# A change to a kernel

A Trainium2 kernel in Tile for eight cores. Each change is traced through the code before it is run; then its result is given, and at the end why.

## The inputs

From the reference program:

~~~python
kernel_name = 'mk_adj_preln_d4_adj_r2_0491ed'
~~~

The reference program's inputs, by name, type and shape, before any split over the cores:

~~~text
x: bfloat16 [64, 128, 128]
adj: bfloat16 [64, 128, 128]
L0_gnn_W: bfloat16 [128, 128]
L0_gnn_b: bfloat16 [128]
L1_gnn_W1: bfloat16 [128, 64]
L1_gnn_b1: bfloat16 [128]
L1_gnn_W2: bfloat16 [128, 128]
L1_gnn_b2: bfloat16 [128]
L1_gnn_Wa: bfloat16 [128, 128]
L1_gnn_Wd1: bfloat16 [128, 128]
L1_gnn_bd1: bfloat16 [128]
L1_gnn_Wd2: bfloat16 [128, 128]
L1_gnn_bd2: bfloat16 [128]
L2_gnn_W1: bfloat16 [128, 128]
L2_gnn_b1: bfloat16 [128]
L2_gnn_W2: bfloat16 [128, 128]
L2_gnn_b2: bfloat16 [128]
L2_gnn_W_ih: bfloat16 [384, 128]
L2_gnn_W_hh: bfloat16 [384, 128]
L2_gnn_b_ih: bfloat16 [384]
L2_gnn_b_hh: bfloat16 [384]
L3_gnn_W: bfloat16 [256, 128]
L3_gnn_b: bfloat16 [128]
~~~

## The kernel

This version passes the check below.

~~~python
import math
import numpy as np
import concourse.bass as bass
import concourse.tile as tile
from concourse import mybir
BF = mybir.dt.bfloat16
F32 = mybir.dt.float32
ALU = mybir.AluOpType
ACTF = mybir.ActivationFunctionType
AX = mybir.AxisListType
G = 8
HG = 4
N = 128
CAPS = [128] * 6 + [122, 112, 98, 82, 64, 48, 36, 26, 18, 18, 8, 8] + [4] * 8
OFFS = [sum(CAPS[:k]) for k in range(len(CAPS) + 1)]
S = OFFS[-1]
CH = [(0, 4), (4, 8), (8, len(CAPS))]
LN2 = math.log(2.0)
def input_shard_spec():
    sh = (("core_a", "core_b", "hbm"), None, None)
    return {"x": sh, "adj": sh}
def runs_of_equal_caps(k0, k1):
    k = k0
    while k < k1:
        e = k
        while e < k1 and CAPS[e] == CAPS[k]:
            e += 1
        yield k, e
        k = e
def kernel(tc, ins, outs):
    nc = tc.nc
    out = outs[0]
    from contextlib import ExitStack
    with tc.block(schedule_with_timeline_sim=True), ExitStack() as es:
        cp = es.enter_context(tc.sbuf_pool(name="const", bufs=1))
        sp = es.enter_context(tc.sbuf_pool(name="main", bufs=1))
        wp = es.enter_context(tc.sbuf_pool(name="work", bufs=2))
        wl = es.enter_context(tc.sbuf_pool(name="loop", bufs=3))
        pc = es.enter_context(tc.psum_pool(name="pc", bufs=1))
        cur = [0]
        def view(t, shape):
            flat = t[:, 0, :] if len(t.shape) == 3 else t[:, :]
            n = int(np.prod(shape[1:]))
            names = " ".join("abc"[:len(shape) - 1])
            return flat[0:shape[0], 0:n].rearrange(f"p ({names}) -> p {names}", **{"abc"[i]: shape[i + 1] for i in range(len(shape) - 1)}) \
                if len(shape) > 2 else flat[0:shape[0], 0:n]
        def wide(dt=F32):
            return pc.tile([N, 2, 512] if dt is F32 else [N, 2, 1024], dt, tag="W", name="pcw", bufs=3)
        def psum(shape, dt=F32, w=False):
            if w or cur[0] == "W":
                return view(wide(dt), shape)
            return view(pc.tile([N, 512] if dt is F32 else [N, 1024], dt, tag=f"c{cur[0]}", name="pcc"), shape)
        def short(n=HG):
            return wp.tile([N, HG, N], BF, tag="short", name="short", bufs=20)[:, 0:n, :]
        last, free_tables = [], []
        def table(ins):
            if last and not free_tables:
                tc.add_manual_dep(ins.ins, last[-1].ins.name,
                                  mybir.DependencyInfo(mybir.DependencyClass.NoSync, mybir.DependencyReason.DATA), reason="table order")
            last.append(ins)
        V, A, P, T = nc.vector, nc.scalar, nc.gpsimd, nc.tensor
        an = [sp.tile([N, HG, N], BF, name=f"an{h}") for h in range(2)]
        xn = [sp.tile([N, HG, N], BF, name=f"xn{h}") for h in range(2)]
        for h in range(2):
            nc.sync.dma_start(out=an[h][:], in_=ins["adj"][h * HG:(h + 1) * HG].rearrange("b i j -> i b j"))
        for h in range(2):
            nc.scalar.dma_start(out=xn[h][:], in_=ins["x"][h * HG:(h + 1) * HG].rearrange("b i j -> i b j"))
        wn = cp.tile([N, 13, N], BF, name="wn")
        w0 = cp.tile([N, N], BF, name="w0")
        br = cp.tile([14, N], BF, name="br")
        w3 = cp.tile([N, 2, N], BF, name="w3")
        def load_bias(nm, row, r):
            nc.gpsimd.dma_start(out=br[row:row + r, :], in_=ins[nm][:].rearrange("(a f) -> a f", a=r))
        iof = cp.tile([N, N], F32, name="iof")
        iop = cp.tile([N, 1], F32, name="iop")
        nc.gpsimd.iota(iof[:], pattern=[[1, N]], base=0, channel_multiplier=0, allow_small_or_imprecise_dtypes=True)
        nc.gpsimd.iota(iop[:], pattern=[[0, 1]], base=0, channel_multiplier=1, allow_small_or_imprecise_dtypes=True)
        nc.sync.dma_start(out=wn[:, 0, 0:64], in_=ins["L1_gnn_W1"][:])
        nc.sync.dma_start(out=wn[:, 1, :], in_=ins["L1_gnn_W2"][:])
        nc.sync.dma_start(out=w0[:], in_=ins["L0_gnn_W"][:])
        for k, nm in enumerate(("L0_gnn_b", "L1_gnn_b1", "L1_gnn_b2", "L1_gnn_bd1", "L1_gnn_bd2", "L2_gnn_b1", "L2_gnn_b2")):
            load_bias(nm, k, 1)
        load_bias("L2_gnn_b_ih", 7, 3)
        load_bias("L2_gnn_b_hh", 10, 3)
        load_bias("L3_gnn_b", 13, 1)
        for k, nm in enumerate(("L1_gnn_Wa", "L1_gnn_Wd1", "L1_gnn_Wd2", "L2_gnn_W1", "L2_gnn_W2")):
            nc.sync.dma_start(out=wn[:, 2 + k, :], in_=ins[nm][:])
        nc.sync.dma_start(out=wn[:, 7:10, :], in_=ins["L2_gnn_W_ih"][:].rearrange("(a o) h -> o a h", a=3))
        nc.sync.dma_start(out=wn[:, 10:13, :], in_=ins["L2_gnn_W_hh"][:].rearrange("(a o) h -> o a h", a=3))
        nc.sync.dma_start(out=w3[:], in_=ins["L3_gnn_W"][:].rearrange("(a d) o -> d a o", a=2))
        ident = cp.tile([N, N], BF, name="ident")
        upper = cp.tile([N, N], BF, name="upper")
        ones = cp.tile([N, N], BF, name="ones")
        iob = cp.tile([N, N], BF, name="iob")
        tie = cp.tile([1, HG, N], BF, name="tie")
        tiec = cp.tile([N, 1], F32, name="tiec")
        db = cp.tile([N, 1], F32, name="db")
        mh = cp.tile([N, G], F32, name="mh")
        def constants():
            V.memset(ones[:], 1.0)
            V.memset(mh[:], -0.5)
            V.tensor_copy(out=iob[:], in_=iof[:])
            V.tensor_scalar(out=ident[:], in0=iob[:], scalar1=iop[:], scalar2=None, op0=ALU.is_equal)
            V.tensor_scalar(out=upper[:], in0=iob[:], scalar1=iop[:], scalar2=None, op0=ALU.is_ge)
            for b in range(HG):
                V.tensor_scalar(out=tie[0:1, b, :], in0=iof[0:1, :], scalar1=-1.0 / 256, scalar2=None, op0=ALU.mult)
            V.tensor_scalar(out=tiec[:], in0=iop[:], scalar1=-1.0 / 256, scalar2=None, op0=ALU.mult)
            V.tensor_scalar(out=db[0:64], in0=iop[0:64], scalar1=-math.sqrt(0.5), scalar2=None, op0=ALU.mult)
            V.tensor_scalar(out=db[64:128], in0=iop[64:128], scalar1=64.0, scalar2=-math.sqrt(0.5), op0=ALU.subtract, op1=ALU.mult)
        at, perm, permT, dn, oh, ohe, oha = [], [], [], [], [], [], []
        dks, rks = [], []
        def structure(h):
            w = h == 0
            mn = wp.tile([N, HG, N], BF, name="mn")
            dk = sp.tile([N, HG], F32, name=f"dk{h}")
            dks.append(dk)
            for b in range(HG):
                V.tensor_scalar(out=mn[:, b, :], in0=an[h][:, b, :], scalar1=0.0, scalar2=None, op0=ALU.not_equal, op1=ALU.add,
                                accum_out=dk[:, b:b + 1])
            key = wp.tile([N, HG], F32, name="key")
            V.tensor_scalar(out=key[:], in0=dk[:], scalar1=tiec[:], scalar2=None, op0=ALU.add)
            dkb = wp.tile([N, HG], BF, name="dkb")
            V.tensor_copy(out=dkb[:], in_=dk[:])
            dg = wp.tile([N, HG], F32, name="dg")
            junka = wp.tile([N, N], BF, name="junka")
            for b in range(HG):
                A.activation(out=junka[:], in_=an[h][:, b, :], func=ACTF.Copy, accum_out=dg[:, b:b + 1])
            yield
            pk = psum([N, HG, N], F32, w)
            for b in range(HG):
                T.matmul(pk[:, b, :], lhsT=dkb[:, b:b + 1].broadcast_to([N, N]), rhs=ident[:], start=True, stop=False)
                T.matmul(pk[:, b, :], lhsT=ones[0:1, :], rhs=tie[:, b, :], start=False, stop=True)
            rk = sp.tile([N, HG], F32, name=f"rk{h}")
            rks.append(rk)
            junk = wp.tile([N, N], BF, name="junk")
            pm = sp.tile([N, HG, N], BF, name=f"pm{h}")
            for b in range(HG):
                V.tensor_scalar(out=junk[:], in0=pk[:, b, :], scalar1=key[:, b:b + 1], scalar2=None, op0=ALU.is_gt,
                                op1=ALU.add, accum_out=rk[:, b:b + 1])
                V.tensor_scalar(out=pm[:, b, :], in0=iob[:], scalar1=rk[:, b:b + 1], scalar2=None, op0=ALU.is_equal)
            perm.append(pm)
            dge = wp.tile([N, HG], F32, name="dge")
            P.tensor_scalar(out=dge[:], in0=dg[:], scalar1=1e-8, scalar2=None, op0=ALU.add)
            d = sp.tile([N, HG], F32, name=f"dn{h}")
            P.tensor_tensor(out=d[:], in0=dge[:], in1=mh[:, 0:HG], op=ALU.pow)
            dn.append(d)
            yield
            p2 = psum([N, HG, N], F32, w)
            for b in range(HG):
                T.matmul(p2[:, b, :], lhsT=an[h][:, b, :], rhs=pm[:, b, :], start=True, stop=True)
            ap = wp.tile([N, HG, N], BF, name="ap")
            A.copy(out=ap[:], in_=p2[:])
            ap2 = wp.tile([N, HG, N], BF, name="ap2")
            A.activation(out=ap2[:], in_=p2[:], func=ACTF.Square)
            mp = wp.tile([N, HG, N], BF, name="mp")
            V.tensor_scalar(out=mp[:], in0=ap[:], scalar1=0.0, scalar2=None, op0=ALU.not_equal)
            yield
            pr = psum([N, HG, N], F32, w)
            T.matmul(pr[:], lhsT=upper[:], rhs=mp[:], start=True, stop=True)
            rm = wp.tile([N, HG, N], BF, name="rm")
            V.tensor_tensor(out=rm[:], in0=pr[:], in1=mp[:], op=ALU.mult)
            yield
            o = sp.tile([N, HG, S], BF, name=f"oh{h}")
            oe = sp.tile([N, HG, S], BF, name=f"oe{h}")
            oa = sp.tile([N, HG, S], BF, name=f"oa{h}")
            oh.append(o)
            ohe.append(oe)
            oha.append(oa)
            def times(fac, dst, eng, ka, kb, b0, b1):
                for k0, k1 in runs_of_equal_caps(ka, kb):
                    c, n = CAPS[k0], k1 - k0
                    eng.tensor_tensor(
                        out=dst[:, b0:b1, OFFS[k0]:OFFS[k1]].rearrange("p b (n c) -> p b n c", n=n),
                        in0=o[:, b0:b1, OFFS[k0]:OFFS[k1]].rearrange("p b (n c) -> p b n c", n=n),
                        in1=fac[:, b0:b1, 0:c].unsqueeze(2).broadcast_to([N, b1 - b0, n, c]), op=ALU.mult)
            for k0, k1 in CH:
                for k in range(k0, k1):
                    c = CAPS[k]
                    V.tensor_scalar(out=o[:, :, OFFS[k]:OFFS[k] + c], in0=rm[:, :, 0:c], scalar1=float(k + 1), scalar2=None,
                                    op0=ALU.is_equal)
                times(ap, oe, V, k0, k1, 0, HG)
                yield
                if h == 0 and k0 < CH[2][0]:
                    times(ap2, oa, P, k0, k1, 0, HG)
            p3 = psum([N, HG, N], BF, w)
            for b in range(HG):
                T.transpose(p3[:, b, :], pm[:, b, :], ident[:])
            t = sp.tile([N, HG, N], BF, name=f"pmT{h}")
            A.copy(out=t[:], in_=p3[:])
            permT.append(t)
            yield
            p1 = psum([N, HG, N], BF)
            for b in range(HG):
                T.transpose(p1[:, b, :], an[h][:, b, :], ident[:])
            t = sp.tile([N, HG, N], BF, name=f"at{h}")
            A.copy(out=t[:], in_=p1[:])
            at.append(t)
            yield
            def late():
                for k0, k1 in CH if h else CH[2:]:
                    times(ap2, oa, P, k0, k1, 0, HG)
                    yield
            squares[h] = late
        squares = {}
        def later(h):
            yield from squares[h]()
        wt = cp.tile([N, 13, N], BF, name="wt")
        bc = cp.tile([N, 14], F32, name="bc")
        rs2 = cp.tile([N, 1], F32, name="rs2")
        b2f = cp.tile([N, 1], F32, name="b2f")
        brz = cp.tile([N, 2], F32, name="brz")
        w3c = cp.tile([N, 2, N], BF, name="w3c")
        def weights_first():
            V.tensor_copy(out=wn[:, 0, 64:128], in_=wn[:, 0, 0:64])
            pw = psum([N, 2, N], BF)
            for k in range(2):
                T.transpose(pw[:, k, :], wn[:, k, :], ident[:])
            A.copy(out=wt[:, 0:2, :], in_=pw)
            pb = psum([N, 14], BF)
            T.transpose(pb, br[:], ident[0:14, 0:14])
            V.tensor_copy(out=bc[:], in_=pb)
            V.reduce_sum(out=rs2[:], in_=wn[:, 1, :], axis=AX.X)
            V.tensor_scalar(out=b2f[:], in0=rs2[:], scalar1=-LN2, scalar2=bc[:, 2:3], op0=ALU.mult, op1=ALU.add)
        def weights_rest():
            for k0, k1 in ((2, 7), (7, 13)):
                pw = psum([N, k1 - k0, N], BF)
                for k in range(k0, k1):
                    T.transpose(pw[:, k - k0, :], wn[:, k, :], ident[:])
                A.copy(out=wt[:, k0:k1, :], in_=pw)
            P.tensor_tensor(out=brz[:], in0=bc[:, 7:9], in1=bc[:, 10:12], op=ALU.add)
            P.tensor_tensor(out=w3c[:, 0, :], in0=w3[:, 0, :], in1=w3[:, 1, :], op=ALU.subtract)
            P.tensor_copy(out=w3c[:, 1, :], in_=w3[:, 1, :])
        def sel(k):
            return ident[0:14, k:k + 1].broadcast_to([14, N])
        def bias(out, k, n=HG, start=True):
            T.matmul(out, lhsT=sel(k), rhs=br[:, :].unsqueeze(1).broadcast_to([14, n, N]), start=start, stop=False)
        def stats(src, n):
            st = wp.tile([N, HG, 6], F32, name="st", bufs=4)
            mv = wp.tile([N, HG, 2], F32, name="mv", bufs=4)
            for b in range(n):
                V.bn_stats(out=st[:, b, :], in_=src[:, b, :])
            for b in range(n):
                V.bn_aggr(out=mv[:, b, :], in_=st[:, b, :])
            ve = wp.tile([N, HG], F32, name="ve", bufs=4)
            P.tensor_scalar(out=ve[:, 0:n], in0=mv[:, 0:n, 1], scalar1=1e-5, scalar2=None, op0=ALU.add)
            rs = wp.tile([N, HG], F32, name="rs", bufs=4)
            P.tensor_tensor(out=rs[:, 0:n], in0=ve[:, 0:n], in1=mh[:, 0:n], op=ALU.pow)
            return mv, rs
        def norm(src, n=HG):
            mv, rs = stats(src, n)
            y = short(n)
            for b in range(n):
                V.tensor_scalar(out=y[:, b, :], in0=src[:, b, :], scalar1=mv[:, b, 0:1], scalar2=rs[:, b:b + 1],
                                op0=ALU.subtract, op1=ALU.mult)
            return y
        def to_T(src, n=HG, keep=False):
            p = psum([N, n, N], BF)
            for b in range(n):
                T.transpose(p[:, b, :], src[:, b, :], ident[:])
            t = wp.tile([N, HG, N], BF, name="h2T", bufs=3)[:, 0:n, :] if keep else short(n)
            A.activation(out=t, in_=p[:], func=ACTF.Relu)
            return t
        x1 = []
        def layer0(h):
            dd = short()
            for b in range(HG):
                A.activation(out=dd[:, b, :], in_=ident[:], func=ACTF.Copy, scale=dn[h][:, b:b + 1])
            p = psum([N, HG, N])
            for b in range(HG):
                T.matmul(p[:, b, :], lhsT=an[h][:, b, :], rhs=dd[:, b, :], start=True, stop=True)
            ats = short()
            A.copy(out=ats, in_=p[:])
            yield
            mv, rs = stats(xn[h], HG)
            r2 = wp.tile([N, HG], F32, name="r2")
            P.tensor_tensor(out=r2[:], in0=rs[:], in1=dn[h][:], op=ALU.mult)
            r3 = wp.tile([N, HG], F32, name="r3")
            P.tensor_tensor(out=r3[:], in0=mv[:, :, 0], in1=r2[:], op=ALU.mult)
            nb = wp.tile([N, HG], F32, name="nb")
            P.tensor_scalar(out=nb[:], in0=r3[:], scalar1=-1.0, scalar2=None, op0=ALU.mult)
            hd = short()
            for b in range(HG):
                A.activation(out=hd[:, b, :], in_=xn[h][:, b, :], func=ACTF.Relu, scale=r2[:, b:b + 1], bias=nb[:, b:b + 1])
            yield
            p = psum([N, HG, N])
            for b in range(HG):
                T.matmul(p[:, b, :], lhsT=hd[:, b, :], rhs=ats[:, b, :], start=True, stop=True)
            sT = short()
            A.copy(out=sT, in_=p[:])
            yield
            po = psum([N, HG, N])
            T.matmul(po[:], lhsT=ident[:], rhs=xn[h][:], start=True, stop=False)
            bias(po[:], 0, start=False)
            for b in range(HG):
                T.matmul(po[:, b, :], lhsT=sT[:, b, :], rhs=w0[:], start=False, stop=(b == HG - 1))
            t = sp.tile([N, HG, N], BF, name=f"x1{h}")
            A.copy(out=t[:], in_=po[:])
            x1.append(t)
            yield
        gs = []
        def basis(h):
            for q in range(2):
                g = sp.tile([N, S], BF, name=f"g{h}{q}")
                pk = wp.tile([N, S], BF, name="packed")
                for part in (CH[0:2], CH[2:3]):
                    pe = wide()
                    s0 = OFFS[part[0][0]]
                    for ci, (k0, k1) in enumerate(part):
                        lo, hi = OFFS[k0], OFFS[k1]
                        for u in range(2):
                            T.matmul(pe[64 * u:64 * u + 64, ci, 0:hi - lo], lhsT=ones[:, 0:64], rhs=ohe[h][:, 2 * q + u, lo:hi],
                                     start=True, stop=True)
                    e0 = OFFS[part[-1][1]]
                    flat = pe[:].rearrange("p a c -> p (a c)")[:, 0:e0 - s0]
                    table(A.activation(out=g[:, s0:e0], in_=flat, func=ACTF.Derivative_Erf, bias=db[:], scale=math.sqrt(0.5) * 63.0 / 5.0))
                    if h == 0:
                        A.copy(out=pk[:, s0:e0], in_=flat)
                    else:
                        V.tensor_copy(out=pk[:, s0:e0], in_=flat)
                    yield
                for u in range(2):
                    for v in range(2):
                        nc.sync.dma_start(out=ohe[h][64 * v:64 * v + 64, 2 * q + u, :], in_=pk[64 * u:64 * u + 64, :])
                gs.append(g)
        rfs = []
        def layer1_pre(h):
            y = norm(x1[h])
            yield
            h1T = to_T(y)
            yield
            p = psum([N, HG, N])
            for b in range(HG):
                T.matmul(p[:, b, :], lhsT=h1T[:, b, :], rhs=wt[:, 2, :], start=True, stop=True)
            rf = short()
            A.copy(out=rf[:], in_=p[:])
            rfs.append(rf)
            yield
        def layer1(h):
            rf = rfs[h]
            acc = psum([N, HG, N])
            items = [(q, k0, k1) for q in range(2) for k0, k1 in CH]
            hs, msgs = {}, {}
            for i in range(len(items) + 2):
                if i < len(items):
                    q, k0, k1 = items[i]
                    lo, hi = OFFS[k0], OFFS[k1]
                    w = hi - lo
                    g = gs[2 * h + q]
                    p1 = wide()
                    for u in range(2):
                        T.matmul(p1[:, u, 0:w], lhsT=wt[64 * u:64 * u + 64, 0, :], rhs=g[64 * u:64 * u + 64, lo:hi], start=True, stop=True)
                    hh = wl.tile([N, 2, 512], BF, name="hh")
                    table(A.activation(out=hh[:, :, 0:w], in_=p1[:, :, 0:w], func=ACTF.Softplus, bias=bc[:, 1:2], scale=math.sqrt(math.pi) / 2))
                    p3 = wide()
                    for u in range(2):
                        T.matmul(p3[:, u, 0:w], lhsT=rf[:, 2 * q + u, :], rhs=oha[h][:, 2 * q + u, lo:hi], start=True, stop=True)
                    gg = wl.tile([N, 2, 512], BF, name="gg")
                    if i % 2 == 1:
                        V.tensor_copy(out=gg[:, :, 0:w], in_=p3[:, :, 0:w])
                    else:
                        A.copy(out=gg[:, :, 0:w], in_=p3[:, :, 0:w])
                    hs[i] = (hh, gg)
                if 1 <= i <= len(items):
                    q, k0, k1 = items[i - 1]
                    w = OFFS[k1] - OFFS[k0]
                    hh, gg = hs.pop(i - 1)
                    p2 = wide()
                    for u in range(2):
                        T.matmul(p2[:, u, 0:w], lhsT=wt[:, 1, :], rhs=hh[:, u, 0:w], start=True, stop=True)
                    msg = wl.tile([N, 2, 512], BF, name="msg")
                    V.scalar_tensor_tensor(out=msg[:, :, 0:w], in0=p2[:, :, 0:w], scalar=b2f[:], in1=gg[:, :, 0:w], op0=ALU.add, op1=ALU.mult)
                    msgs[i - 1] = msg
                if i >= 2:
                    q, k0, k1 = items[i - 2]
                    msg = msgs.pop(i - 2)
                    for k in range(k0, k1):
                        c, a = CAPS[k], OFFS[k] - OFFS[k0]
                        T.matmul(acc[:, 2 * q:2 * q + 2, 0:c], lhsT=wt[:, 3, :], rhs=msg[:, :, a:a + c], start=(k == 0),
                                 stop=(k == len(CAPS) - 1))
                    if k1 == len(CAPS):
                        zf = wp.tile([N, 2, N], F32, tag="wide", name="zf", bufs=4)
                        table(A.activation(out=zf[:], in_=acc[:, 2 * q:2 * q + 2, :], func=ACTF.Softplus, bias=bc[:, 3:4], scale=1.0))
                        zT = short(2)
                        V.tensor_scalar(out=zT, in0=zf[:], scalar1=-LN2, scalar2=None, op0=ALU.add)
                        zs[h, q] = zT
                yield
        zs = {}
        x2 = [sp.tile([N, HG, N], BF, name=f"x2{h}") for h in range(2)]
        def layer1_post(h, b0, b1):
            n = b1 - b0
            p = psum([N, n, N])
            for b in range(b0, b1):
                T.matmul(p[:, b - b0, :], lhsT=zs[h, b // 2][:, b % 2, :], rhs=wt[:, 4, :], start=True, stop=True)
            y2 = short(n)
            A.copy(out=y2, in_=p[:])
            yield
            p = psum([N, n, N])
            bias(p[:], 4, n)
            for b in range(n):
                T.matmul(p[:, b, :], lhsT=permT[h][:, b0 + b, :], rhs=y2[:, b, :], start=False, stop=(b == n - 1))
            V.tensor_tensor(out=x2[h][:, b0:b1, :], in0=p[:], in1=x1[h][:, b0:b1, :], op=ALU.add)
            yield
        x3 = [sp.tile([N, HG, N], BF, name=f"x3{h}") for h in range(2)]
        mid = {}
        def layer2a(h, b0, b1):
            n = b1 - b0
            y = norm(x2[h][:, b0:b1, :], n)
            yield
            hT = to_T(y, n, True)
            yield
            p = psum([N, n, N])
            T.matmul(p[:], lhsT=wt[:, 5, :], rhs=hT, start=True, stop=True)
            m1 = short(n)
            A.activation(out=m1, in_=p[:], func=ACTF.Relu, bias=bc[:, 5:6], scale=1.0)
            yield
            p = psum([N, n, N])
            bias(p[:], 6, n)
            for b in range(n):
                T.matmul(p[:, b, :], lhsT=m1[:, b, :], rhs=wt[:, 6, :], start=False, stop=(b == n - 1))
            m2 = short(n)
            V.tensor_scalar(out=m2, in0=p[:], scalar1=0.0, scalar2=None, op0=ALU.max)
            yield
            p = psum([N, n, N])
            for b in range(n):
                T.matmul(p[:, b, :], lhsT=m2[:, b, :], rhs=at[h][:, b0 + b, :], start=True, stop=True)
            mg = wp.tile([N, HG, N], BF, name="mg", bufs=3)[:, 0:n, :]
            V.tensor_scalar(out=mg, in0=p[:], scalar1=0.0, scalar2=None, op0=ALU.max)
            for a in range(b0, b1, 2):
                mid[h, a] = hT[:, a - b0:a - b0 + 2, :], mg[:, a - b0:a - b0 + 2, :]
            yield
        def layer2b(h, b0, b1):
            n = b1 - b0
            hT, mg = mid[h, b0]
            w = psum([N, 2, 2, N])
            T.matmul(w[:, 0], lhsT=wt[:, 10, :], rhs=hT, start=True, stop=False)
            T.matmul(w[:, 0], lhsT=wt[:, 7, :], rhs=mg, start=False, stop=True)
            T.matmul(w[:, 1], lhsT=wt[:, 11, :], rhs=hT, start=True, stop=False)
            T.matmul(w[:, 1], lhsT=wt[:, 8, :], rhs=mg, start=False, stop=True)
            r = short(n)
            table(A.activation(out=r, in_=w[:, 0], func=ACTF.Sigmoid, bias=brz[:, 0:1], scale=1.0))
            z = short(n)
            table(A.activation(out=z, in_=w[:, 1], func=ACTF.Sigmoid, bias=brz[:, 1:2], scale=1.0))
            yield
            w = psum([N, 2, 2, N])
            T.matmul(w[:, 0], lhsT=wt[:, 12, :], rhs=hT, start=True, stop=True)
            T.matmul(w[:, 1], lhsT=wt[:, 9, :], rhs=mg, start=True, stop=False)
            t1 = short(n)
            V.scalar_tensor_tensor(out=t1, in0=w[:, 0], scalar=bc[:, 12:13], in1=r, op0=ALU.add, op1=ALU.mult)
            T.matmul(w[:, 1], lhsT=ident[:], rhs=t1, start=False, stop=True)
            nn = short(n)
            table(A.activation(out=nn, in_=w[:, 1], func=ACTF.Tanh, bias=bc[:, 9:10], scale=1.0))
            yield
            d = short(n)
            V.tensor_tensor(out=d, in0=hT, in1=nn, op=ALU.subtract)
            d2 = short(n)
            V.tensor_tensor(out=d2, in0=d, in1=z, op=ALU.mult)
            p = psum([N, n, N])
            for b in range(n):
                T.matmul(p[:, b, :], lhsT=nn[:, b, :], rhs=ident[:], start=(b == 0), stop=False)
            for b in range(n):
                T.matmul(p[:, b, :], lhsT=d2[:, b, :], rhs=ident[:], start=False, stop=(b == n - 1))
            V.tensor_tensor(out=x3[h][:, b0:b1, :], in0=p[:], in1=x2[h][:, b0:b1, :], op=ALU.add)
            yield
        pqs, mine, every = {}, {}, {}
        def layer3_pre(h, b0, b1):
            y = norm(x3[h][:, b0:b1, :], 2)
            yield
            hT = to_T(y, 2)
            yield
            pq = wp.tile([N, 2, 2, N], BF, name="pq", bufs=3)
            p = psum([N, 2, 2, N])
            bias(p[:, :, 0, :], 13, 2)
            for u in range(2):
                for a in range(2):
                    T.matmul(p[:, u, a, :], lhsT=hT[:, u, :], rhs=w3c[:, a, :], start=False, stop=(u == 1 and a == 1))
            A.copy(out=pq[:], in_=p[:])
            pqs[h, b0] = pq
            yield
        def layer3(h, b0, b1):
            pq = pqs[h, b0]
            vv = oha[h][:, b0:b1, :]
            for ci, (k0, k1) in enumerate(CH):
                lo, hi = OFFS[k0], OFFS[k1]
                w = hi - lo
                p1 = wide()
                for u in range(2):
                    T.matmul(p1[:, u, 0:w], lhsT=pq[:, u, 1, :], rhs=oh[h][:, b0 + u, lo:hi], start=True, stop=False)
                    for ka, kb in runs_of_equal_caps(k0, k1):
                        c, n = CAPS[ka], kb - ka
                        mm = T.matmul(p1[:, u, OFFS[ka] - lo:OFFS[kb] - lo], lhsT=pq[:, u, 0, :],
                                 rhs=perm[h][:, b0 + u, 0:c].unsqueeze(1).broadcast_to([N, n, c]), start=False, stop=(kb == k1))
                rl = wl.tile([N, 2, 512], BF, name="rl")
                A.activation(out=rl[:, :, 0:w], in_=p1[:, :, 0:w], func=ACTF.Relu)
                eng = P if ci == 1 and b0 == 0 else V
                eng.tensor_tensor(out=vv[:, :, lo:hi], in0=ohe[h][:, b0:b1, lo:hi], in1=rl[:, :, 0:w], op=ALU.mult)
                yield
            pes[h, b0] = mm
            yield
        pes = {}
        def folds(h, b0, b1):
            vv = oha[h][:, b0:b1, :]
            def slot(k, n=1):
                return vv[:, :, OFFS[k]:OFFS[k] + n * CAPS[k]]
            def fold(a, b):
                V.tensor_tensor(out=a, in0=a, in1=b, op=ALU.max)
            fold(slot(0, 2), slot(2, 2))
            fold(slot(18, 4), slot(22, 4))
            fold(slot(12)[:, :, 0:CAPS[13]], slot(13))
            fold(slot(10)[:, :, 0:CAPS[11]], slot(11))
            fold(slot(8)[:, :, 0:CAPS[9]], slot(9))
            fold(slot(18, 2), slot(20, 2))
            fold(slot(14), slot(15))
            fold(slot(16), slot(17))
            fold(slot(8)[:, :, 0:CAPS[10]], slot(10))
            fold(slot(12)[:, :, 0:CAPS[14]], slot(14))
            fold(slot(18), slot(19))
            fold(slot(0, 2), slot(4, 2))
            fold(slot(16)[:, :, 0:CAPS[18]], slot(18))
            fold(slot(8)[:, :, 0:CAPS[12]], slot(12))
            fold(slot(6)[:, :, 0:CAPS[7]], slot(7))
            fold(slot(0), slot(1))
            fold(slot(8)[:, :, 0:CAPS[16]], slot(16))
            fold(slot(0)[:, :, 0:CAPS[6]], slot(6))
            fold(slot(0)[:, :, 0:CAPS[8]], slot(8))
            yield
        def close(h, b0, b1, after=None):
            vv = oha[h][:, b0:b1, :]
            pt = psum([N, 2, N], BF)
            for u in range(2):
                t = T.transpose(pt[:, u, :], vv[:, u, 0:N], ident[:])
                if after in pes:
                    tc.add_manual_dep(t.ins, pes[after].ins.name,
                                      mybir.DependencyInfo(mybir.DependencyClass.NoSync, mybir.DependencyReason.DATA), reason="PE order")
            mr = short(2)
            A.activation(out=mr, in_=pt[:], func=ACTF.Relu)
            yield
            finish(h, b0, mr, [permT[h][:, b0 + u, :] for u in range(2)])
            yield
        def finish(h, b0, mr, order):
            p = psum([N, 2, N])
            for u in range(2):
                for e in range(2):
                    T.matmul(p[64 * u:64 * u + 64, e, :], lhsT=ident[:, e:N:2], rhs=x3[h][:, b0 + u, :], start=(e == 0), stop=False)
            for u in range(2):
                for e in range(2):
                    T.matmul(p[64 * u:64 * u + 64, e, :], lhsT=order[u][:, e:N:2], rhs=mr[:, u, :], start=False, stop=(e == 1))
            t = sp.tile([N, 2 * N], BF, name=f"mine{h}{b0}")
            V.tensor_copy(out=t[:], in_=p[:].rearrange("p e f -> p (e f)"))
            mine[h, b0] = t
        def send(h, b0, b1):
            ev = sp.tile([N, 8, 2 * N], BF, name=f"every{h}{b0}")
            with tc.collective(replica_groups=[list(range(8))], shared_outs=[ev[:]], sems=1) as cc:
                (recv,) = cc.sems
                cc.remote_dma_broadcast_einops(ev[:], mine[h, b0][:], remote_sem=recv, repeat="R p f -> S p R f")
                cc.wait_inc(recv, 16, acquire=[ev[:]])
            ov = out.rearrange("(r h q u) (p e) f -> h q u p r (e f)", r=8, h=2, q=2, u=2, e=2)
            for u in range(2):
                eng = nc.sync if u == 0 or h == 0 else nc.scalar
                eng.dma_start(out=ov[h, b0 // 2, u], in_=ev[64 * u:64 * u + 64])
            yield
        short_of_slots = []
        def flag():
            caps = cp.tile([N, len(CAPS)], F32, name="caps")
            for k, e in runs_of_equal_caps(0, len(CAPS)):
                P.memset(caps[:, k:e], float(CAPS[k]))
            over = cp.tile([N, 2, HG], BF, name="over")
            for h in range(2):
                has = wp.tile([N, HG, len(CAPS)], F32, name="has")
                V.tensor_tensor(out=has[:], in0=caps[:].unsqueeze(1).broadcast_to([N, HG, len(CAPS)]),
                                in1=rks[h][:].unsqueeze(2).broadcast_to([N, HG, len(CAPS)]), op=ALU.is_gt)
                cnt = wp.tile([N, HG], F32, name="cnt")
                V.reduce_sum(out=cnt[:], in_=has[:], axis=AX.X)
                V.tensor_tensor(out=over[:, h, :], in0=dks[h][:], in1=cnt[:], op=ALU.is_gt)
            p = psum([16, G])
            T.matmul(p, lhsT=ones[:, 0:16], rhs=over[:].rearrange("p h b -> p (h b)"), start=True, stop=True)
            own = cp.tile([16, G], BF, name="own")
            V.tensor_copy(out=own[:], in_=p)
            each = cp.tile([16, 8, G], BF, name="each")
            with tc.collective(replica_groups=[list(range(8))], shared_outs=[each[:]], sems=1) as cc:
                (recv,) = cc.sems
                cc.remote_dma_broadcast_einops(each[:], own[:], remote_sem=recv, repeat="R p f -> S p R f")
                cc.wait_inc(recv, 16, acquire=[each[:]])
            anyf = cp.tile([1, 1], F32, name="anyf")
            V.reduce_max(out=anyf[:], in_=each[0:1].rearrange("p r f -> p (r f)"), axis=AX.X)
            anyi = cp.tile([1, 1], mybir.dt.int32, name="anyi")
            V.tensor_copy(out=anyi[:], in_=anyf[:])
            short_of_slots.append(nc.values_load(anyi[:], min_val=0, max_val=N))
        def dense():
            with tc.If(short_of_slots[0] > 0), tc.sbuf_pool(name="dense", bufs=1) as dp:
                free_tables.append(True)
                cur[0] = 0
                def run(stage, *where):
                    for _ in stage(*where):
                        pass
                def rows(h, b, i):
                    pa = psum([N, 4, N])
                    for e in range(4):
                        T.matmul(pa[:, e, :], lhsT=ident[:, bass.ds(i + e, 1)].broadcast_to([N, N]), rhs=an[h][:, b, :], start=True, stop=True)
                    return pa
                def dense_layer1(h, b, h1T):
                    p = psum([N, N])
                    T.matmul(p, lhsT=wt[:, 2, :], rhs=h1T[:, b, :], start=True, stop=True)
                    rfT = dp.tile([N, N], F32, name="rfT")
                    V.tensor_copy(out=rfT[:], in_=p)
                    ys = dp.tile([N, N], F32, name="ys")
                    with tc.For_i(0, N, 4) as i:
                        pa = rows(h, b, i)
                        g = wp.tile([N, 4, N], BF, tag="short", name="dgauss", bufs=20)[0:64]
                        A.activation(out=g, in_=pa[0:64], func=ACTF.Derivative_Erf, bias=db[0:64], scale=math.sqrt(0.5) * 63.0 / 5.0)
                        sq = wl.tile([N, 4, N], F32, tag="hh", name="dsq")
                        A.activation(out=sq[:], in_=pa, func=ACTF.Square)
                        p1 = view(wide(), [N, 4, N])
                        T.matmul(p1, lhsT=wt[0:64, 0, :], rhs=g, start=True, stop=True)
                        hh = short()
                        A.activation(out=hh[:], in_=p1, func=ACTF.Softplus, bias=bc[:, 1:2], scale=math.sqrt(math.pi) / 2)
                        p2 = view(wide(), [N, 4, N])
                        T.matmul(p2, lhsT=wt[:, 1, :], rhs=hh[:], start=True, stop=True)
                        ms = wl.tile([N, 4, N], F32, tag="msg", name="dms")
                        V.scalar_tensor_tensor(out=ms[:], in0=p2, scalar=b2f[:], in1=sq[:], op0=ALU.add, op1=ALU.mult)
                        mr = wl.tile([N, 4, N], F32, tag="gg", name="dmr")
                        V.tensor_tensor(out=mr[:], in0=ms[:], in1=rfT[:].unsqueeze(1).broadcast_to([N, 4, N]), op=ALU.mult)
                        V.reduce_sum(out=ys[:, bass.ds(i, 4)], in_=mr[:], axis=AX.X)
                    yb = dp.tile([N, N], BF, name="yb")
                    V.tensor_copy(out=yb[:], in_=ys[:])
                    p = psum([N, N])
                    T.matmul(p, lhsT=wt[:, 3, :], rhs=yb[:], start=True, stop=True)
                    zf = dp.tile([N, N], F32, name="dzf")
                    A.activation(out=zf[:], in_=p, func=ACTF.Softplus, bias=bc[:, 3:4], scale=1.0)
                    zT = dp.tile([N, N], BF, name="dzT")
                    V.tensor_scalar(out=zT[:], in0=zf[:], scalar1=-LN2, scalar2=None, op0=ALU.add)
                    p = psum([N, 1, N])
                    bias(p, 4, 1)
                    T.matmul(p[:, 0, :], lhsT=zT[:], rhs=wt[:, 4, :], start=False, stop=True)
                    V.tensor_tensor(out=x2[h][:, b, :], in0=p[:, 0, :], in1=x1[h][:, b, :], op=ALU.add)
                def dense_layer3(h, b0):
                    pq = pqs[h, b0]
                    mx = dp.tile([N, 2, N], F32, name="mx")
                    for u in range(2):
                        with tc.For_i(0, N, 4) as i:
                            pa = rows(h, b0 + u, i)
                            p1 = view(wide(), [N, 4, N])
                            T.matmul(p1, lhsT=pq[:, u, 1, :], rhs=ident[:].unsqueeze(1).broadcast_to([N, 4, N]), start=True, stop=False)
                            T.matmul(p1, lhsT=pq[:, u, 0, :], rhs=ident[:, bass.ds(i, 4)].unsqueeze(2).broadcast_to([N, 4, N]), start=False, stop=True)
                            rl = wl.tile([N, 4, N], F32, tag="rl", name="drl")
                            A.activation(out=rl[:], in_=p1, func=ACTF.Relu)
                            pr = wl.tile([N, 4, N], F32, tag="msg", name="dpr")
                            V.tensor_tensor(out=pr[:], in0=rl[:], in1=pa, op=ALU.mult)
                            V.reduce_max(out=mx[:, u, bass.ds(i, 4)], in_=pr[:], axis=AX.X)
                    mb = dp.tile([N, 2, N], BF, name="mb")
                    V.tensor_copy(out=mb[:], in_=mx[:])
                    pt = psum([N, 2, N], BF)
                    for u in range(2):
                        T.transpose(pt[:, u, :], mb[:, u, :], ident[:])
                    mr = short(2)
                    A.copy(out=mr, in_=pt)
                    finish(h, b0, mr, [ident[:], ident[:]])
                for h in range(2):
                    h1T = to_T(norm(x1[h]), HG, True)
                    for b in range(HG):
                        dense_layer1(h, b, h1T)
                    run(layer2a, h, 0, HG)
                    for b0 in (0, 2):
                        run(layer2b, h, b0, b0 + 2)
                        run(layer3_pre, h, b0, b0 + 2)
                        dense_layer3(h, b0)
                        run(send, h, b0, b0 + 2)
        def chain(bank, *stages):
            for stage, *where in stages:
                for _ in stage(*where):
                    yield bank
        def wait(n):
            for _ in range(n):
                yield
        def call(f):
            f()
            yield
        def weave(*gens):
            live = [(c, chain(c, *st)) for c, *st in gens]
            while live:
                for item in list(live):
                    cur[0] = item[0]
                    if next(item[1], None) is None:
                        live.remove(item)
        lo, hi, al = (0, 2), (2, 4), (0, 4)
        E = mybir.EngineType
        with tc.manual_schedule(engines={E.DVE, E.Pool}):
            constants()
            weave((0, (structure, 0)))
        with tc.manual_schedule(engines={E.Pool}):
            weave((0, (call, weights_first), (basis, 0), (layer0, 0), (call, weights_rest), (layer1_pre, 0), (later, 0)))
            weave((1, (structure, 1), (basis, 1)))
            flag()
        with tc.manual_schedule(engines={E.Pool}):
            weave((0, (layer1, 0)), (1, (layer0, 1), (layer1_pre, 1)), (1, (later, 1)))
        weave((1, (layer1, 1)), (0, (layer1_post, 0, *al), (layer2a, 0, *al)), ("W", (wait, 6), (layer1_post, 1, *lo), (layer2a, 1, *lo)))
        with tc.manual_schedule(engines={E.PE}):
            weave((1, (layer1_post, 1, *hi), (layer2a, 1, *hi), (layer2b, 1, *hi), (layer3_pre, 1, *hi)), (0, (layer2b, 0, *lo), (layer3_pre, 0, *lo)),
                  ("W", (layer2b, 0, *hi), (layer3_pre, 0, *hi)), ("W", (layer2b, 1, *lo), (layer3_pre, 1, *lo)))
            weave(("W", (layer3, 0, *lo), (folds, 0, *lo)), ("W", (layer3, 0, *hi), (folds, 0, *hi)))
            weave((0, (layer3, 1, *lo), (folds, 1, *lo)), (1, (close, 0, *lo, (1, 0)), (send, 0, *lo), (close, 0, *hi, (1, 0)), (send, 0, *hi)))
            weave(("W", (layer3, 1, *hi), (folds, 1, *hi), (close, 1, *hi), (send, 1, *hi)), (0, (wait, 3), (close, 1, *lo, (1, 2)), (send, 1, *lo)))
        dense()
~~~

## The check

Each version is built for the chip and then run in the instruction-level simulator with its race detector on. The run must end, and the outputs must be finite and agree with the reference within bounds. A version can fail by a data race, a semaphore race, a deadlock, NaN or inf, wrong values, a read of memory that it has not written, or a refusal by the build. The simulator fills memory that was never written with NaN and refuses most reads of bytes that still belong to an earlier tile. Tile gives a tile its slot at its first write; tiles of one tag take their slots in the order in which the code first writes them, while other ready work may be reordered; a deadlock over slots is found when the kernel is built.

## Change 1, to the kernel above

~~~diff
--- before.py
+++ after.py
@@ -693,7 +693,7 @@
         with tc.manual_schedule(engines={E.Pool}):
             weave((0, (layer1, 0)), (1, (layer0, 1), (layer1_pre, 1)), (1, (later, 1)))
         weave((1, (layer1, 1)), (0, (layer1_post, 0, *al), (layer2a, 0, *al)), ("W", (wait, 6), (layer1_post, 1, *lo), (layer2a, 1, *lo)))
-        with tc.manual_schedule(engines={E.PE}):
+        with tc.manual_schedule(engines={E.PE, E.Activation}):
             weave((1, (layer1_post, 1, *hi), (layer2a, 1, *hi), (layer2b, 1, *hi), (layer3_pre, 1, *hi)), (0, (layer2b, 0, *lo), (layer3_pre, 0, *lo)),
                   ("W", (layer2b, 0, *hi), (layer3_pre, 0, *hi)), ("W", (layer2b, 1, *lo), (layer3_pre, 1, *lo)))
             weave(("W", (layer3, 0, *lo), (folds, 0, *lo)), ("W", (layer3, 0, *hi), (folds, 0, *hi)))
~~~

### Trace

1. The diff has one hunk with one altered line. The engine set of the last `tc.manual_schedule` goes from `{E.PE}` to `{E.PE, E.Activation}`. It covers the four last weaves: the tail of layer 1 and layer 2, `layer3_pre`, `layer3`, `folds`, `close`, `send`. No shape, index, tag or `bufs` changes. The tags written or read there by ScalarE are `short` (20), `h2T` (3), `pq` (3), `rl` (3), and PSUM `W` (3), `c0`, `c1` (1 each).

2. Meaning of the line: the body of `manual_schedule` is not printed. Its name and use indicate that listed engines keep the order of the code. So before the change TensorE was held to code order and ScalarE could be reordered; now both are held. VectorE stays free.

3. Do the explicit edges contradict code order? `table` points from a new activation to `last[-1]`, an earlier one. `close` adds its edge only under `if after in pes`, thus to a matmul already written. All explicit edges point backwards, so no cycle arises from them alone.

4. The other source of cycles is slots: a tile whose slot is freed only by readers later in the code. PSUM `c0`/`c1` in the first weave: each `psum(...)` is read by ScalarE or VectorE before the stage's next `yield`, as in `A.copy(out=pq[:], in_=p[:])`. Each slot is therefore free in code order.

5. `h2T` and `mg`: layer2a runs for (0, al), (1, lo), (1, hi), which makes three tiles each for `bufs=3`. These close with no reuse before `dense`.

6. `pq`: `pq = wp.tile([N, 2, 2, N], BF, name="pq", bufs=3)`, one tile per `layer3_pre`, and the first weave calls it four times. Does a slot come free for the fourth? Count the rounds. The chains (0, lo), (0, hi) and (1, lo) run layer2b (3 yields) and layer3_pre (3), so their copies are written in round 6. Chain (1, hi) runs layer1_post (2), layer2a (5), layer2b (3), then layer3_pre (3), so its copy is written in round 13. The three slots go to (0, lo), (0, hi), (1, lo); the copy for (1, hi) is the fourth first write and needs one back.

7. Who frees one? The readers of `pqs[h, b0]` are the matmuls of `layer3`, `lhsT=pq[:, u, 1, :]` and `lhsT=pq[:, u, 0, :]`, over three chunks of `CH`. All lie in the second weave or later, after the fourth copy in the code. For (0, lo) the last reader is in chunk 2; for (0, hi) likewise; (1, lo) is read only in the third weave.

8. Before the change this still ran: TensorE went on past the matmuls of `layer3_pre(1, hi)` into `layer3`, while ScalarE could take `A.activation(out=rl[:, :, 0:w], in_=p1[:, :, 0:w], func=ACTF.Relu)` ahead of the waiting copy. The c1 bank held by that copy is not needed in the second weave, which uses `wide()`.

9. With ScalarE in code order, the copy for (1, hi) precedes every `rl` Relu. Can TensorE reach chunk 2 of (0, lo) without any Relu? The second weave alternates: lo chunk 0 takes W slot 1, hi chunk 0 takes slot 2, lo chunk 1 takes slot 3. Then hi chunk 1 calls `wide()` for a fourth tile of tag `W`, `bufs=3`. Its slot returns only after the Relu of lo chunk 0 has read `p1`. The earlier W tiles of the first weave are drained by then, so three is the maximum available. TensorE stops at hi chunk 1, and lo chunk 2 comes after it in TensorE's held order.

10. The cycle: the copy of `pq` (1, hi) waits for the release of `pq` (0, lo); that waits for lo chunk 2's matmuls; those stand behind hi chunk 1's, which wait for a W slot; that waits for lo chunk 0's Relu; that stands behind the copy. Taking (0, hi)'s slot instead needs hi chunk 2, which is later still. VectorE's freedom does not help, since no VectorE instruction frees a W slot here or reads `pq`.

11. Remaining places, briefly: `rl` has three slots with VectorE multiplies following each Relu, and `close` and `send` read tiles already written. None is reached before the cycle.

12. Weighing: the slot cycle depends on no timing, only on both engines being held to code order. Nothing in the line alters data or semaphores, so no other fault competes. The forecast is a deadlock over `pq` and `W` slots, found when the kernel is built.

Verdict before the run: it deadlocks (chance of passing: 5 in 100).

### Result

The version deadlocked.

~~~text
concourse.bass_interp.DeadlockException: Deadlock detected!
Tile pq_1411 (needed by I-1418, InstTensorCopy from kernel.py::476) is waiting for a slot of tag 'pq' (without tag= or offset=, a tile's tag is its name) of pool 'work' (bufs=3); all of that tag's slots are held by pq_1337, pq_1345, pq_1353.
Tile pcw_1447 (needed by I-1448, InstMatmult from kernel.py::487) is waiting for a slot of tag 'W' of pool 'pc' (bufs=3); all of that tag's slots are held by pcw_1419, pcw_1427, pcw_1435.
If the tiles on a line above must be live at the same time, raise bufs= for their tag or give some of them another tag.
Core 0, ins I-1425, InstActivation from kernel.py::493 deadlocked waiting for instruction I-1418, InstTensorCopy from kernel.py::476 to start in instruction I-1425
Core 0, ins I-1426, InstTensorTensor from kernel.py::495 deadlocked waiting for instruction I-1425, InstActivation from kernel.py::493 to complete in instruction I-1426
Core 0, ins I-1433, InstActivation from kernel.py::493 deadlocked waiting for instruction I-1425, InstActivation from kernel.py::493 to start in instruction I-1433
Core 0, ins I-1434, InstTensorTensor from kernel.py::495 deadlocked waiting for instruction I-1433, InstActivation from kernel.py::493 to complete in instruction I-1434
Core 0, ins I-1445, InstActivation from kernel.py::493 deadlocked waiting for instruction I-1433, InstActivation from kernel.py::493 to start in instruction I-1445
Core 0, ins I-1449, InstMatmult from kernel.py::490 deadlocked waiting for instruction I-1448, InstMatmult from kernel.py::487 to start in instruction I-1449
Core 0, ins I-1450, InstMatmult from kernel.py::490 deadlocked waiting for instruction I-1449, InstMatmult from kernel.py::490 to start in instruction I-1450
Core 0, ins I-1450, InstMatmult from kernel.py::490 deadlocked waiting for instruction I-1448, InstMatmult from kernel.py::487 to start in instruction I-1450
Core 0, ins I-1451, InstMatmult from kernel.py::490 deadlocked waiting for in
~~~

## Trying a fix

Steps 6, 9 and 10 found this: pq_1411, needed by I-1418, finds pq_1337, pq_1345 and pq_1353 in the three slots; I-1425 waits behind it, and pcw_1447 finds W held. A fourth `pq` slot breaks the cycle and keeps ScalarE's order.

~~~diff
--- before.py
+++ after.py
@@ -468,5 +468,5 @@
             hT = to_T(y, 2)
             yield
-            pq = wp.tile([N, 2, 2, N], BF, name="pq", bufs=3)
+            pq = wp.tile([N, 2, 2, N], BF, name="pq", bufs=4)
             p = psum([N, 2, 2, N])
             bias(p[:, :, 0, :], 13, 2)
~~~

Four copies now have four slots, so I-1418 needs no `layer3` read and the Relus can free W. The other tags there release in code order; `short` sees about 14 later writes across a `z`, below 20. The slot adds 1024 bytes per partition: about 209184 in all with `dense`, against about 212800. The risks are that space estimate and a hidden wait of the ScalarE DMA in `send`, which has no ScalarE compute after it before `dense`. Chance of passing: 88 in 100.

The patched version passed the check.

The run confirms that four `pq` slots suffice with TensorE and ScalarE both listed. The patch cures the fault and keeps the whole change, giving up 1024 bytes per partition. The pass shows that the tiles fit, but it confirms neither the total of 209184 nor the count of about 14 for `short`. No other printed tag in that block calls for the same mending. The patched version was not run on a chip.

## Why change 1 failed

When an engine is held to code order, at least one slot of the tag must come free without an instruction that stands behind the waiting first write on that engine. The rule combines `bufs` and the call order with the message's start-order waits; the body of `manual_schedule` is not printed. The original has the same `pq`, `W` and `layer3` lines. There ScalarE was not held, so the Relus could go ahead of the waiting copy.

On a chip. The build stops while the instructions are being ordered, so no program exists and nothing reaches a chip.

The trace in hindsight. Steps 6 to 10 decided it. Step 1's list of the tags that ScalarE reads leaves out `bc`, `brz` and the `every` tiles that its DMAs in `send` read; none of these tags has more tiles than slots in the block, so the cycle is not touched. Step 11 is false in a detail that does not bear on the cycle: by `eng = P if ci == 1 and b0 == 0 else V`, the multiply after the Relu of lo chunk 1 runs on GpSimd, not on VectorE. Step 12 asks for more than the cycle needs: the hold on ScalarE is enough, since lo chunk 2 needs a `W` tile of its own, first written after `pcw_1447`. Step 2 was a reading of the name `manual_schedule`; the "to start" wait of the activation I-1425 on the copy settles it for ScalarE. The printed waits between matmuls lie within the one tile `pcw_1447`, so they do not by themselves show that TensorE is held. Step 8's account of how the original escapes is supported by its pass, but its actual ScalarE order is not printed. The patched version passes with both engines still listed, so the hold on ScalarE deadlocked only together with the three `pq` slots.

To carry over. When one more engine is held to code order, check every tag whose tiles outnumber its `bufs`: at least one earlier tile that holds a slot must be released without an instruction that stands, on that engine, behind the write awaiting the slot or behind an instruction that needs that write.
